# A change to a kernel

A Trainium2 kernel in Tile for eight cores. Each change is traced through the code before it is run; then its result is given, and at the end why.

## The inputs

From the reference program:

~~~python
kernel_name = 'mk_cond_resid_d4_seqx_r2_d6897f'
~~~

The reference program's inputs, by name, type and shape, before any split over the cores:

~~~text
x: bfloat16 [32, 128, 2048]
cond_128: bfloat16 [32, 128]
fside_S_0: bfloat16 [128]
L0_cond_weight: bfloat16 [128, 32, 9]
L0_cond_c_weight: bfloat16 [128, 128]
L1_cond_W0: bfloat16 [128, 128]
L1_cond_b0: bfloat16 [128]
L1_cond_W1: bfloat16 [128, 128]
L1_cond_b1: bfloat16 [128]
L1_cond_W2: bfloat16 [128, 8]
L1_cond_b2: bfloat16 [8]
L1_cond_weight: bfloat16 [8, 128, 128, 1]
L1_cond_bias_k: bfloat16 [8, 128]
L2_cond_weight: bfloat16 [128, 32, 9]
L2_cond_c_weight: bfloat16 [128, 128]
L3_cond_W0: bfloat16 [128, 128]
L3_cond_b0: bfloat16 [128]
L3_cond_W1: bfloat16 [128, 128]
L3_cond_b1: bfloat16 [128]
L3_cond_W2: bfloat16 [128, 8]
L3_cond_b2: bfloat16 [8]
L3_cond_weight: bfloat16 [8, 128, 128, 1]
L3_cond_bias_k: bfloat16 [8, 128]
~~~

## The kernel

This version passes the check below.

~~~python
import math
from concourse import mybir
from concourse.libnrt import PhysicalAddress, logical_to_physical_core_id
from concourse.masks import make_identity
from concourse.replica_groups import get_dma_mask_from_physical
ALL = ("core_a", "core_b", "hbm")
ET = mybir.EngineType
ACT = mybir.ActivationFunctionType
OP = mybir.AluOpType
BF = mybir.dt.bfloat16
F32 = mybir.dt.float32
P, L, K, NS, NE = 128, 2048, 9, 4, 8
PAD = 4
def input_shard_spec():
    return {"x": (ALL, None, None), "cond_128": (ALL, None)}
def rep(ap, n):
    return ap.unsqueeze(1).broadcast_to([ap.shape[0], n, ap.shape[1]])
def kernel(tc, ins, outs):
    nc = tc.nc
    out = outs[0]
    H = 64
    N = 256
    U = 2 * N
    NU = L // U
    with (
        tc.sbuf_pool(name="const", bufs=1) as cp,
        tc.sbuf_pool(name="work", bufs=2) as wp,
        tc.psum_pool(name="psum", bufs=8) as pp,
    ):
        def ps():
            return pp.tile([P, 512], F32, name="ps", tag="ps")
        def sb(shape, dt, name):
            return cp.tile(shape, dt, name=name)
        condT = sb([P, NS], BF, "condT")
        W0, W1, W2, b0, b1, b2, Wn, bkz, wn, cw = ({} for _ in range(10))
        for l in (1, 3):
            W0[l] = sb([P, P], BF, f"W0_{l}")
            W1[l] = sb([P, P], BF, f"W1_{l}")
            W2[l] = sb([P, NE], BF, f"W2_{l}")
            b0[l] = sb([P, 1], BF, f"b0_{l}")
            b1[l] = sb([P, 1], BF, f"b1_{l}")
            b2[l] = sb([P, NE], BF, f"b2_{l}")
            Wn[l] = sb([P, 8, P], BF, f"Wn_{l}")
            bkz[l] = sb([P, P], BF, f"bkz_{l}")
        for l in (0, 2):
            wn[l] = sb([P, 32 * K], BF, f"wn_{l}")
            cw[l] = sb([P, P], BF, f"cw_{l}")
        fs = sb([P, 1], BF, "fs")
        xs = [sb([P, L + 2 * PAD], BF, f"x{s}") for s in range(NS)]
        x2 = [sb([P, L + 2 * PAD], BF, f"x2_{s}") for s in range(2)]
        mine = [t[:, PAD : PAD + L] for t in xs]
        xin = ins["x"]
        def col(ap):
            return ap.unsqueeze(1)
        def xload(q, s, a, b):
            q.dma_start(out=xs[s][:, PAD + a : PAD + b], in_=xin[s, :, a:b])
        def wl(q, l, name, t):
            src = ins[f"L{l}_cond_{name}"]
            if name in ("W0", "W1", "W2"):
                q.dma_start(out=t[l][:], in_=src[:, :])
            elif name in ("b0", "b1"):
                q.dma_start(out=t[l][:], in_=col(src[:]))
            elif name == "b2":
                q.dma_start(out=t[l][0:1, :], in_=src[:].unsqueeze(0))
            elif name == "weight":
                q.dma_start(out=t[l][:].rearrange("p a i -> p (a i)"), in_=src[:, :, :, :].rearrange("k (h a) i u -> (k h) (a i u)", a=8))
            else:
                q.dma_start(out=t[l][:].rearrange("(k r) o -> k r o", r=16)[:, 0, :], in_=src[:, :])
        with tc.manual_schedule(engines={ET.PE, ET.Activation, ET.DVE, ET.Pool, ET.SP}):
            sy, ac, po = nc.sync, nc.scalar, nc.gpsimd
            zero = sb([P, 512], BF, "zero")
            nc.vector.memset(zero[:], 0.0)
            for l in (1, 3):
                nc.vector.memset(b2[l][:], 0.0)
            warm = sb([P, 1], BF, "warm")
            ones = sb([P, P], BF, "ones")
            nc.vector.memset(ones[:], 1.0)
            ones16 = sb([P, P], BF, "ones16")
            nc.vector.memset(ones16[:], 1.0 / 16)
            sy.dma_start(out=condT[:], in_=ins["cond_128"][:, :].rearrange("b d -> d b"))
            wl(sy, 1, "W0", W0)
            wl(sy, 1, "b0", b0)
            wl(sy, 1, "W1", W1)
            wl(sy, 1, "W2", W2)
            sy.dma_start(out=wn[0][:], in_=ins["L0_cond_weight"][:, :, :].rearrange("o c k -> o (c k)"))
            wl(sy, 1, "weight", Wn)
            xload(sy, 0, 0, 520)
            xload(sy, 0, 520, 1032)
            wl(sy, 3, "W0", W0)
            wl(sy, 3, "b0", b0)
            wl(sy, 3, "W1", W1)
            wl(sy, 3, "W2", W2)
            xload(sy, 0, 1032, L)
            sy.dma_start(out=wn[2][:], in_=ins["L2_cond_weight"][:, :, :].rearrange("o c k -> o (c k)"))
            wl(sy, 3, "weight", Wn)
            for s in (1, 2, 3):
                xload(sy, s, 0, L)
            ac.activation(out=warm[:], in_=zero[:, 0:1], func=ACT.Gelu)
            wl(po, 1, "b1", b1)
            wl(po, 1, "b2", b2)
            ident = sb([P, P], BF, "ident")
            po.memset(ident[:], 0.0)
            po.affine_select(out=ident[:], in_=ident[:], compare_op=OP.not_equal, fill=1.0, base=0, pattern=[[-1, P]], channel_multiplier=1)
            po.dma_start(out=cw[0][:], in_=ins["L0_cond_c_weight"][:, :])
            po.dma_start(out=fs[:], in_=col(ins["fside_S_0"][:]))
            po.memset(bkz[1][:], 0.0)
            wl(po, 1, "bias_k", bkz)
            wl(po, 3, "b1", b1)
            wl(po, 3, "b2", b2)
            po.memset(bkz[3][:], 0.0)
            po.dma_start(out=cw[2][:], in_=ins["L2_cond_c_weight"][:, :])
            wl(po, 3, "bias_k", bkz)
            for t in xs + x2:
                nc.vector.memset(t[:, 0:PAD], 0.0)
                nc.vector.memset(t[:, L + PAD : L + 2 * PAD], 0.0)
            maskh = sb([P, 2], F32, "maskh")
            nc.vector.reduce_sum(out=maskh[:], in_=ident[:].rearrange("p (a h c) -> p h a c", h=2, c=32), axis=mybir.AxisListType.XY)
            pat16 = sb([P, 16], F32, "pat16")
            nc.vector.reduce_sum(out=pat16[:], in_=ident[:].rearrange("p (k r) -> p r k", r=16), axis=mybir.AxisListType.X)
            nc.vector.tensor_scalar(out=pat16[:], in0=pat16[:], scalar1=2.0, scalar2=None, op0=OP.mult)
            identR = sb([P, 2, P], BF, "identR")
            nc.vector.tensor_copy(
                out=identR[:].rearrange("p g (j c) -> p g j c", c=H),
                in_=ident[:].rearrange("p (g c) -> p g c", c=H).unsqueeze(2).broadcast_to([P, 2, 2, H]),
            )
            D, pw = {}, {}
            def conv_weights(l, ts, engs):
                if l not in D:
                    D[l] = sb([P, K, 2, 32], BF, f"D{l}")
                p = ps()
                wv = wn[l][:].rearrange("o (c k) -> o k c", k=K)
                for i, t in enumerate(ts):
                    for g in range(4):
                        r = slice(32 * g, 32 * g + 32)
                        nc.tensor.matmul(p[r, 32 * i : 32 * i + 32], lhsT=wv[:, t, :], rhs=ident[:, r], start=True, stop=t != PAD)
                    if t == PAD:
                        for g in range(4):
                            r = slice(32 * g, 32 * g + 32)
                            nc.tensor.matmul(p[r, 32 * i : 32 * i + 32], lhsT=ident[:, r], rhs=ident[:, r], start=False, stop=True)
                src = p[:, 0 : 32 * len(ts)].rearrange("p (t o) -> p t o", o=32)
                for h, eng in enumerate(engs):
                    o = D[l][:, ts[0] : ts[-1] + 1, h, :]
                    if eng is ac:
                        ac.activation(out=o, in_=src, func=ACT.Copy, scale=maskh[:, h : h + 1])
                    else:
                        eng.tensor_scalar(out=o, in0=src, scalar1=maskh[:, h : h + 1], scalar2=None, op0=OP.mult)
            cb = {}
            def conv_bias_mm(l):
                p = ps()
                nc.tensor.matmul(p[:, 0:P], lhsT=cw[l][:], rhs=ident[:], start=True, stop=True)
                t = sb([P, P], BF, f"cwT{l}")
                ac.copy(out=t[:], in_=p[:, 0:P])
                return t
            def conv_bias(l, t):
                p = ps()
                nc.tensor.matmul(p[:, 0:NS], lhsT=t[:], rhs=condT[:], start=True, stop=True)
                cb[l] = sb([P, NS], BF, f"cb{l}")
                ac.activation(out=cb[l][:], in_=p[:, 0:NS], func=ACT.Identity, bias=fs[:])
            hid, attp, sel, epart = {}, {}, {}, {}
            rs, W2rep, b2rep = {}, {}, {}
            def mlp0(l):
                p = ps()
                nc.tensor.matmul(p[:, 0:NS], lhsT=W0[l][:], rhs=condT[:], start=True, stop=True)
                hid[l, 0] = sb([P, NS], BF, f"h0_{l}")
                ac.activation(out=hid[l, 0][:], in_=p[:, 0:NS], func=ACT.Gelu, bias=b0[l][:])
            def mlp1(l):
                p = ps()
                nc.tensor.matmul(p[:, 0:NS], lhsT=W1[l][:], rhs=hid[l, 0][:], start=True, stop=True)
                hid[l, 1] = sb([P, NS], BF, f"h1_{l}")
                ac.activation(out=hid[l, 1][:], in_=p[:, 0:NS], func=ACT.Gelu, bias=b1[l][:])
            def rep16(l):
                for d, t, nm in ((W2rep, W2, "W2rep"), (b2rep, b2, "b2rep")):
                    d[l] = sb([P, P], BF, f"{nm}{l}")
                    nc.vector.tensor_copy(out=d[l][:].rearrange("p (k h) -> p k h", h=16), in_=t[l][:].unsqueeze(2).broadcast_to([P, NE, 16]))
            def mlp2(l):
                p, pz = ps(), ps()
                nc.tensor.matmul(p[:, 0 : NS * NE], lhsT=ones[:], rhs=rep(b2[l][:], NS), start=True, stop=False)
                for n in range(NS):
                    nc.tensor.matmul(p[:, n * NE : (n + 1) * NE], lhsT=hid[l, 1][:, n : n + 1].broadcast_to([P, P]), rhs=W2[l][:], start=False, stop=n == NS - 1)
                nc.tensor.matmul(pz[:, 0:NS], lhsT=W2rep[l][:], rhs=hid[l, 1][:], start=True, stop=False)
                nc.tensor.matmul(pz[:, 0:NS], lhsT=b2rep[l][:], rhs=ones[:, 0:NS], start=False, stop=True)
                mx = sb([P, NS], F32, f"mx_{l}")
                nc.vector.reduce_max(out=mx[:], in_=p[:, 0 : NS * NE].rearrange("p (n k) -> p n k", n=NS), axis=mybir.AxisListType.X)
                z = sb([P, NS], F32, f"z_{l}")
                nc.vector.tensor_sub(out=z[:], in0=pz[:, 0:NS], in1=mx[:])
                ac.activation(out=z[:], in_=z[:], func=ACT.Tanh, scale=0.5)
                nc.vector.tensor_scalar(out=z[:], in0=z[:], scalar1=-1.0, scalar2=1.0, op0=OP.mult, op1=OP.add)
                nc.vector.reciprocal(out=z[:], in_=z[:])
                sel[l] = sb([P, NS, 16], BF, f"sel_{l}")
                nc.vector.scalar_tensor_tensor(out=sel[l][:], in0=z[:].unsqueeze(2).broadcast_to([P, NS, 16]), scalar=-0.5, in1=rep(pat16[:], NS), op0=OP.add, op1=OP.mult)
                epart[l] = sb([P, NS], BF, f"ep_{l}")
                nc.vector.tensor_scalar(out=epart[l][:], in0=z[:], scalar1=-0.5, scalar2=2.0, op0=OP.add, op1=OP.mult)
            pa, AT, AW, aggb = {}, {}, {}, {}
            def agg_mm(l):
                pa[l] = ps()
                pS = ps()
                AT[l] = sb([P, NS, P], BF, f"AT{l}")
                for a in range(8):
                    nc.tensor.matmul(pa[l][:, 64 * a : 64 * a + 64], lhsT=Wn[l][:, a, :], rhs=sel[l][:], start=True, stop=True)
                nc.tensor.matmul(pS[:, 0:NS], lhsT=ones16[:], rhs=epart[l][:], start=True, stop=True)
                rs[l] = sb([P, NS], F32, f"rs_{l}")
                nc.vector.reciprocal(out=rs[l][:], in_=pS[:, 0:NS])
            def agg_evac(l, ss):
                for s in ss:
                    src = pa[l][:].rearrange("p (a n h) -> p n h a", a=8, n=NS)[:, s]
                    nc.vector.scalar_tensor_tensor(
                        out=AT[l][:, s, :].rearrange("p (h a) -> p h a", a=8),
                        in0=src,
                        scalar=rs[l][:, s : s + 1],
                        in1=ident[:].rearrange("p (h a) -> p h a", a=8),
                        op0=OP.mult,
                        op1=OP.add,
                    )
            def agg_att(l):
                attp[l] = sb([P, NS], BF, f"attp_{l}")
                nc.vector.tensor_mul(out=attp[l][:], in0=epart[l][:], in1=rs[l][:])
            def agg_rep(l, ss):
                a, n = ss[0], len(ss)
                banks = [ps(), ps()]
                w = sb([P, 2, n, P], BF, f"AW{l}_{a}")
                for g in range(2):
                    nc.tensor.matmul(banks[g][:, 0 : n * P], lhsT=identR[:, g, :], rhs=AT[l][:, a : a + n, :], start=True, stop=True)
                ac.copy(out=w[:, 0], in_=banks[0][:, 0 : n * P])
                nc.vector.tensor_copy(out=w[:, 1], in_=banks[1][:, 0 : n * P])
                for i, s in enumerate(ss):
                    AW[l, s] = w[:, :, i, :]
            def agg_bias(l, ss):
                a, n = ss[0], len(ss)
                p = ps()
                nc.tensor.matmul(p[:, 0:n], lhsT=bkz[l][:], rhs=attp[l][:, a : a + n], start=True, stop=False)
                for i, s in enumerate(ss):
                    nc.tensor.matmul(p[:, i : i + 1], lhsT=AT[l][:, s, :], rhs=cb[l - 1][:, s : s + 1], start=False, stop=i == n - 1)
                t = sb([P, n], F32, f"aggb{l}_{a}")
                nc.vector.tensor_copy(out=t[:], in_=p[:, 0:n])
                for i, s in enumerate(ss):
                    aggb[l, s] = t[:, i : i + 1]
            y = {}
            def conv_mm(l, q, ts=range(K)):
                s, u = divmod(q, NU)
                if 0 in ts:
                    y[l, q] = [ps(), ps()]
                banks = y[l, q]
                src = xs[s] if l == 0 else x2[s % 2]
                for t in ts:
                    for g in range(2):
                        r = slice(H * g, H * g + H)
                        for j in range(2):
                            c = u * U + j * N + t
                            nc.tensor.matmul(banks[g][H * j : H * j + H, 0:N], lhsT=D[l][r, t, :, :].rearrange("p h o -> p (h o)"), rhs=src[r, c : c + N], start=t == 0, stop=t == K - 1)
            def conv_evac(l, q):
                banks = y[l, q]
                t = wp.tile([P, 2, N], BF, name=f"y{l}", bufs=4)
                ac.copy(out=t[:, 0, :], in_=banks[0][:, 0:N])
                nc.vector.tensor_copy(out=t[:, 1, :], in_=banks[1][:, 0:N])
                y[l, q] = t
            def conv(l, q):
                conv_mm(l, q)
                conv_evac(l, q)
            def mix(l, q):
                s, u = divmod(q, NU)
                t = y.pop((l - 1, q))
                banks = [ps(), ps()]
                for g in range(2):
                    for j in range(2):
                        r = slice(H * j, H * j + H)
                        for h in range(2):
                            o = slice(H * h, H * h + H)
                            nc.tensor.matmul(banks[j][o, 0:N], lhsT=AW[l, s][r, g, o], rhs=t[r, g, :], start=g == 0, stop=g == 1)
                dst = x2[s % 2][:, PAD + u * U : PAD + u * U + U] if l == 1 else mine[s][:, u * U : u * U + U]
                ac.activation(out=dst[:, 0:N], in_=banks[0][:, 0:N], func=ACT.Identity, bias=aggb[l, s])
                nc.vector.tensor_scalar(out=dst[:, N:U], in0=banks[1][:, 0:N], scalar1=aggb[l, s], scalar2=None, op0=OP.add)
            rest = list(range(1, NS))
            def warm_up(n, w):
                p = ps()
                for _ in range(n):
                    nc.tensor.matmul(p[:, 0:w], lhsT=zero[:, 0:P], rhs=zero[:, 0:w], start=True, stop=True)
            warm_up(5, 512)
            mlp0(1)
            warm_up(1, 256)
            mlp1(1)
            rep16(1)
            mlp2(1)
            conv_weights(0, range(0, 4), (ac, ac))
            conv_weights(0, range(4, 9), (ac, ac))
            conv_mm(0, 0, range(0, 4))
            agg_mm(1)
            agg_evac(1, [0])
            conv_mm(0, 0, range(4, 9))
            conv_evac(0, 0)
            agg_rep(1, [0])
            cwT0 = conv_bias_mm(0)
            mlp0(3)
            rep16(3)
            conv_mm(0, 1, range(0, 5))
            conv_bias(0, cwT0)
            mlp1(3)
            conv_mm(0, 1, range(5, 9))
            conv_evac(0, 1)
            agg_att(1)
            agg_bias(1, [0])
            mix(1, 0)
            mlp2(3)
            conv_weights(2, range(9), (ac, ac))
            mix(1, 1)
            conv(0, 2)
            agg_mm(3)
            agg_evac(3, [0])
            conv_mm(2, 0)
            conv_evac(2, 0)
            agg_rep(3, [0])
            cwT2 = conv_bias_mm(2)
            mix(1, 2)
            conv_bias(2, cwT2)
            agg_att(3)
            conv_mm(0, 3)
            agg_bias(3, [0])
            mix(3, 0)
            conv_evac(0, 3)
            nq = NS * NU
            for q in range(1, nq):
                if q + 3 < nq:
                    conv(0, q + 3)
                conv(2, q)
                if q > 1:
                    mix(3, q - 1)
                if q == 1:
                    agg_evac(1, rest)
                    agg_rep(1, rest)
                    agg_bias(1, rest)
                if q + 2 < nq:
                    mix(1, q + 2)
                if q == 2:
                    agg_evac(3, rest)
                if q == 3:
                    agg_rep(3, rest)
                    agg_bias(3, rest)
            mix(3, nq - 1)
        pieces = [(s, c, 512) for s in range(NS) for c in range(0, L, 512)]
        recv = cp.tile([P, NS, 7, L], BF, name="recv")
        outv = out[:, :, :].rearrange("(r s) c l -> s c r l", r=8)
        sets = ((1, 2, 3), (4, 5, 6, 7))
        with tc.collective(replica_groups=[list(range(8))], shared_outs=[recv[:]], sems=2 * len(pieces)) as cc:
            for arm in tc.SwitchCoreId(engines=[ET.Pool, ET.SP], n=128):
                rank = arm.logical % 8
                base = arm.logical - rank
                phys = [logical_to_physical_core_id(base + r, 0) for r in range(8)]
                inc = [bin(get_dma_mask_from_physical(phys[r], phys[0])).count("1") for r in range(8)]
                if rank == 0:
                    cc.wait_entry_barrier(synchronizes=[recv[:]])
                    for i, (s, c, w) in enumerate(pieces):
                        sl = slice(c, c + w)
                        nc.sync.dma_start(out=outv[s, :, 0, sl], in_=mine[s][:, sl])
                        for k, rs in enumerate(sets):
                            a, b = rs[0], rs[-1] + 1
                            cc.wait_inc(cc.sems[2 * i + k], sum(inc[r] for r in rs), acquire=[recv[:, s, a - 1 : b - 1, sl]])
                            nc.sync.dma_start(out=outv[s, :, a:b, sl], in_=recv[:, s, a - 1 : b - 1, sl])
                else:
                    k = 0 if rank in sets[0] else 1
                    tgt = PhysicalAddress.from_phys(phys[0])
                    mask = get_dma_mask_from_physical(arm.pa.phys, phys[0])
                    for i, (s, c, w) in enumerate(pieces):
                        sl = slice(c, c + w)
                        cc.remote_dma(recv[:, s, rank - 1, sl], mine[s][:, sl], remote_sem=cc.sems[2 * i + k], pid=tgt.pnc, routing_id=tgt.rid, dma_engine_mask=mask)
~~~

## The check

Each version is built for the chip and then run in the instruction-level simulator with its race detector on. The run must end, and the outputs must be finite and agree with the reference within bounds. A version can fail by a data race, a semaphore race, a deadlock, NaN or inf, wrong values, a read of memory that it has not written, or a refusal by the build. The simulator fills memory that was never written with NaN and refuses most reads of bytes that still belong to an earlier tile. Tile gives a tile its slot at its first write; tiles of one tag take their slots in the order in which the code first writes them, while other ready work may be reordered; a deadlock over slots is found when the kernel is built. The race detector takes semaphore waits and drains, with what follows from them, as order. Queue order serves between TensorE's matmuls and transposes, except in the row-tile case below; on another engine it does not order a compute instruction's write after an earlier compute instruction's read, whatever the distance. It also counts as data races, when nothing orders them, two engines on one PSUM bank and 32-partition quadrant, reads included; two matmuls from different row tiles of one tiling mode into one bank and quadrant; and two Pool instructions in which different Q7 cores both read or both write the same 16 partitions, the cores being counted from each operand's start partition. A wait on an engine's compute instruction covers its earlier compute instructions. Most reads of SBUF or PSUM bytes last written under another tensor's name are refused, padding included.

## Change 1, to the kernel above

~~~diff
--- before.py
+++ after.py
@@ -83,8 +83,8 @@
             wl(sy, 1, "W1", W1)
             wl(sy, 1, "W2", W2)
             sy.dma_start(out=wn[0][:], in_=ins["L0_cond_weight"][:, :, :].rearrange("o c k -> o (c k)"))
+            xload(sy, 0, 0, 520)
             wl(sy, 1, "weight", Wn)
-            xload(sy, 0, 0, 520)
             xload(sy, 0, 520, 1032)
             wl(sy, 3, "W0", W0)
             wl(sy, 3, "b0", b0)
@@ -276,28 +276,30 @@
                     nc.tensor.matmul(p[:, 0:w], lhsT=zero[:, 0:P], rhs=zero[:, 0:w], start=True, stop=True)
             warm_up(5, 512)
             mlp0(1)
-            warm_up(1, 256)
+            warm_up(2, 256)
             mlp1(1)
+            warm_up(3, 256)
             rep16(1)
             mlp2(1)
             conv_weights(0, range(0, 4), (ac, ac))
             conv_weights(0, range(4, 9), (ac, ac))
+            warm_up(2, 256)
             conv_mm(0, 0, range(0, 4))
             agg_mm(1)
             agg_evac(1, [0])
+            agg_att(1)
+            cwT0 = conv_bias_mm(0)
             conv_mm(0, 0, range(4, 9))
             conv_evac(0, 0)
             agg_rep(1, [0])
-            cwT0 = conv_bias_mm(0)
+            conv_bias(0, cwT0)
             mlp0(3)
             rep16(3)
             conv_mm(0, 1, range(0, 5))
-            conv_bias(0, cwT0)
+            agg_bias(1, [0])
             mlp1(3)
             conv_mm(0, 1, range(5, 9))
             conv_evac(0, 1)
-            agg_att(1)
-            agg_bias(1, [0])
             mix(1, 0)
             mlp2(3)
             conv_weights(2, range(9), (ac, ac))
@@ -305,35 +307,39 @@
             conv(0, 2)
             agg_mm(3)
             agg_evac(3, [0])
+            agg_att(3)
+            cwT2 = conv_bias_mm(2)
             conv_mm(2, 0)
             conv_evac(2, 0)
             agg_rep(3, [0])
-            cwT2 = conv_bias_mm(2)
+            conv_bias(2, cwT2)
             mix(1, 2)
-            conv_bias(2, cwT2)
-            agg_att(3)
             conv_mm(0, 3)
             agg_bias(3, [0])
             mix(3, 0)
             conv_evac(0, 3)
+            agg_evac(1, [1])
             nq = NS * NU
             for q in range(1, nq):
+                s1, r1 = divmod(q + 3, 4)
+                if r1 == 3 and s1 + 1 < NS:
+                    agg_evac(1, [s1 + 1])
+                s3, r3 = divmod(q + 2, 4)
+                if r3 == 0 and s3 < NS:
+                    agg_evac(3, [s3])
                 if q + 3 < nq:
                     conv(0, q + 3)
                 conv(2, q)
+                if r1 == 0 and s1 < NS:
+                    agg_rep(1, [s1])
+                    agg_bias(1, [s1])
+                if r3 == 1 and 0 < s3 < NS:
+                    agg_rep(3, [s3])
+                    agg_bias(3, [s3])
                 if q > 1:
                     mix(3, q - 1)
-                if q == 1:
-                    agg_evac(1, rest)
-                    agg_rep(1, rest)
-                    agg_bias(1, rest)
                 if q + 2 < nq:
                     mix(1, q + 2)
-                if q == 2:
-                    agg_evac(3, rest)
-                if q == 3:
-                    agg_rep(3, rest)
-                    agg_bias(3, rest)
             mix(3, nq - 1)
         pieces = [(s, c, 512) for s in range(NS) for c in range(0, L, 512)]
         recv = cp.tile([P, NS, 7, L], BF, name="recv")
~~~

### Trace

1. The diff, hunk by hunk.
 - `xload(sy, 0, 0, 520)` moves ahead of `wl(sy, 1, "weight", Wn)` on the SP queue; it touches `xs[0]` columns 4..523 and `Wn[1]`.
 - `warm_up(1, 256)` becomes `warm_up(2, 256)`; `warm_up(3, 256)` is added after `mlp1(1)` and `warm_up(2, 256)` before the first `conv_mm`. Each takes one `ps` bank and reads `zero`.
 - `agg_att(1)`, `conv_bias_mm(0)`, `conv_bias(0, ...)` and `agg_bias(1, [0])` move earlier; likewise `agg_att(3)`, `conv_bias_mm(2)`, `conv_bias(2, ...)`.
 - `agg_evac(1, [1])` runs before the loop. Inside it, the batched work on `rest` becomes one sample at a time. This touches `pa[l]`, `AT[l]`, `AW{l}_{a}`, `aggb{l}_{a}`.

2. SP order. Both transfers write separate tiles: `out=xs[s][:, PAD + a : PAD + b]` and `out=t[l][:]...`. The pad memsets cover columns 0..3 and 2052..2055 of `xs[0]`, disjoint from 4..523. Nothing on SP waits for compute there, so the swap changes arrival time alone.

3. Warm-up operands. `lhsT=zero[:, 0:P], rhs=zero[:, 0:w]` with w = 256 stays inside `zero` of [128, 512], which the first DVE memset writes in full. The output is 256 fp32, 1 KiB of a 2 KiB bank. Every matmul has `start=True`, so no stale accumulation enters.

4. Does a warm-up bank, which nobody reads, pass unsafely to the next tile? The third one stands right before `conv_mm(0, 0, range(0, 4))`, whose matmuls use 64-row tiles: `D[l][r, t, :, :]` with `r` = 0..63 or 64..127. If a conv bank gets that slot, a 128-row matmul's write is followed by a 64-row one's. The conflict rule concerns different row tiles of one tiling mode; the warm-up uses the whole array, another mode. The Trainium skill's TensorE page says matmuls start and end in program order. The first conv tap has `start=t == 0`, which overwrites its output, and only columns 0..255 of its 128 partitions are read. On the other side, `conv_mm` writes `banks[g]` only from row group g and `mix` writes `banks[j]` only from row group j, so no bank mixes row tiles inside a tile's life.

5. Slot pressure. `bufs=8`, one tag. Can `pa[1]` held for longer exhaust the banks or block a rotation? In the passing code `pa[1]` already outlives dozens of `ps` tiles, from `agg_mm(1)` to q = 1, so strict rotation would have stalled there; a long-lived tile just occupies one slot. Now `pa[1]` lives to q = 8 and `pa[3]` to q = 10: two slots held, six left.
 - Startup: `conv_mm(0, 0)` holds 2, `pa[1]` 1, `pS` 1, `conv_bias_mm` 1: five.
 - `conv_mm(0, 1, range(0, 5))` holds 2, `pa[1]` 1, `agg_bias` 1, then `mlp1` 1: five.
 - Around `conv_mm(0, 3)`: `pa[1]`, `pa[3]`, 2 conv banks, `agg_bias` 1, `mix(3, 0)` 2: seven even if nothing is released early.
 - Loop: `conv(0, q+3)`, `conv(2, q)`, `agg_rep`, `agg_bias`, `mix` each take 1 or 2, and each is evacuated by ACT or DVE instructions that precede the next allocation in code order. Those evacuations depend on earlier work only, so no cycle forms.

6. Loop by hand, layer 1. NU = 4, nq = 16.
 - Before the loop: evac sample 1.
 - q = 1: q+3 = 4, (s1, r1) = (1, 0): `agg_rep(1, [1])` and `agg_bias(1, [1])`. First need is `mix(1, 4)` at q = 2.
 - q = 4: (1, 3): evac sample 2. q = 5: (2, 0): rep and bias 2. Needed by `mix(1, 8)` at q = 6.
 - q = 8: (2, 3): evac 3. q = 9: (3, 0): rep and bias 3. Needed by `mix(1, 12)` at q = 10.
 - q = 12: (3, 3), but s1 + 1 = 4 is not below NS. q = 13: (4, 0), excluded. Every key `AW[1, s]` and `aggb[1, s]` exists in time.

7. Layer 3.
 - q = 1: (s3, r3) = (0, 3), nothing. q = 2: (1, 0): evac 1. q = 3: (1, 1): rep and bias 1. Needed by `mix(3, 4)` at q = 5.
 - q = 6 and 7 serve sample 2, needed at q = 9. q = 10 and 11 serve sample 3, needed at q = 13.
 - q = 14 gives (4, 0) and q = 15 gives (4, 1), both excluded by `s3 < NS`. The final `mix(3, 15)` uses sample 3, present.

8. Moved reads at startup. `agg_att(1)` reads `epart[1]` (from `mlp2(1)`) and `rs[1]` (from `agg_mm(1)`), both earlier. `agg_bias(1, [0])` reads `bkz[1]` (Pool memset, then DMA), `attp[1]`, `AT[1][:, 0]` and `cb[0]`; `conv_bias(0, cwT0)` now stands above it. `conv_bias` reads `condT`, `fs` and `cwT0`, all with earlier writers. For layer 3, `agg_att(3)` follows `agg_mm(3)`, and `conv_bias(2, cwT2)` precedes `agg_bias(3, [0])`. Most of these edges run across engines; Tile derives their semaphores from the accesses.

9. In-order stall? The earlier ACT copy of `cwT0` waits on a PE matmul that needs `cw[0]` and `ident` from Pool. Of the other engines, Pool waits at most for DVE memsets of `b2`, issued near the start. PE reaches that matmul after `agg_mm(1)`, which needs `sel[1]` from DVE and `Wn[1]` from SP. No arrow returns to the waiting ACT instruction.

10. Partial writes of `AT[l]`. `agg_evac(1, [2])` writes columns of sample 2 while PE may read sample 1 through `AT[l][:, a : a + n, :]`: different bytes. `pa[l]` has its own bank, read by DVE only after the agg matmuls, so PE writes elsewhere do not meet it.

11. New shapes. `agg_rep` with n = 1 streams 128 columns into `banks[g][:, 0 : n * P]`, the form sample 0 already takes. Names `AW1_1`, `AW1_2`, `AW1_3` and their `aggb` counterparts are distinct. Three 512-byte `AW` tiles replace one of 1536; the added `aggb` padding is around a hundred bytes. `s1, r1, s3, r3` shadow nothing a helper closes over, and `rest` is merely unused.

12. `y` and the sample buffers. At iteration q the order conv(0, q+3), conv(2, q), mix(3, q-1), mix(1, q+2) is kept, so live `y0` and `y2` tiles stay within four. `conv(2, q)` needs the right halo of piece q+1, written by `mix(1, q+1)` one trip earlier; `mix(3, q-1)` overwrites `mine` only behind the reads of `conv(0, q+3)`.

13. Weighing. No fault emerges. The riskiest new access is the unread warm-up bank ahead of the row-tiled `conv_mm`; program-order matmuls and `start=t == 0` close it. The next, two long-held `pa` banks, closes on the count of seven out of eight. The forecast is a pass.

Verdict before the run: it passes the check (chance of passing: 90 in 100).

### Result

The version passed the check.

## Why change 1 passed

A near version read memory that it had not written, or went out of bounds:

~~~text
concourse.bass_interp.WorkerFailure: Worker process crashed during simulation: 1 (exit code 1), 2 (exit code 1), 3 (exit code 1), 4 (exit code 1), 5 (exit code 1), 6 (exit code 1), 7 (exit code 1), 8 (exit code 1)
Worker 1 raised RuntimeError: Attempt to read data for sbuf tensor AT1_312 (id: 51) accessed memory that's uninitialized
(The other workers' errors are in this exception's `raised`, and on stderr.)
~~~

From that version to this one:

~~~diff
--- before.py
+++ after.py
@@ -323,6 +323,6 @@
             for q in range(1, nq):
                 s1, r1 = divmod(q + 3, 4)
-                if q > 1 and r1 == 3 and s1 < NS:
-                    agg_evac(1, [s1])
+                if r1 == 3 and s1 + 1 < NS:
+                    agg_evac(1, [s1 + 1])
                 s3, r3 = divmod(q + 2, 4)
                 if r3 == 0 and s3 < NS:
~~~

Layer 1's per-sample split depends on each column block of `AT[1]` being written before `agg_rep` reads it. In the loop, `r1 == 3` comes one trip before `r1 == 0`, when `divmod` has not yet advanced `s1`. The evacuation must therefore name the next sample: `agg_evac(1, [s1 + 1])`. At q = 4, (1, 3) writes sample 2, and q = 5, (2, 0), reads it. At q = 8, (2, 3) writes sample 3, and q = 9 reads it. Sample 1 is written before the loop, and `s1 + 1 < NS` drops the q = 12 trip.

The near version called `agg_evac(1, [s1])`. Its q = 4 trip wrote sample 1 again, so at q = 5 `lhsT=identR[:, g, :], rhs=AT[l][:, a : a + n, :]` with a = 2 read columns that nothing had written. Its message names `AT1_312`, so the tile is `AT[1]`; the q = 5 matmul is the likely reader. Its `q > 1` changed nothing, as `r1 == 3` first occurs at q = 4. The deciding rule, that a read of unwritten memory is refused, comes from the stated check and the message.

Layer 3 needs no offset: its evacuation runs at `r3 == 0`, when `s3` has already advanced, and `agg_rep` follows at `r3 == 1`.

On a chip. No chip run of this version is shown, and a pass in the simulator leaves that open.

The trace in hindsight. The forecast was right. Step 6 decides it: its hand run gives "q = 4: (1, 3): evac sample 2. q = 5: (2, 0): rep and bias 2", exactly the pairing that the near version broke. Step 7 does the same for layer 3. Recounted, the loop indices, the seven banks of step 5 and the 512 and 1536 bytes of step 11 hold. Step 13 ranked the warm-up bank and the long-held `pa` banks as the main risks and left out the `s1 + 1` offset, which the near run shows to be the fragile line. The result settles those two doubts, the long-held `pa` banks at the build, the warm-up bank for the simulator only.

To carry over. When a batched producer is split into one call per sample inside a pipelined loop, run the index arithmetic for each trip and check that the sample produced is the one the next trip consumes, especially where the producer fires before the `divmod` quotient advances.
